# A change to a kernel

A Trainium2 kernel in raw Bass. Each change is traced through the code before it is run; then its result is given, and at the end why.

## The inputs

The reference program's inputs, by name, type and shape:

~~~text
x: float32 [1, 2048, 256]
ctx_1024: float32 [1, 1601, 256]
L0_xattn_w_q: float32 [256, 256]
L0_xattn_b_q: float32 [256]
L0_xattn_w_k: float32 [256, 256]
L0_xattn_b_k: float32 [256]
L0_xattn_w_v: float32 [256, 256]
L0_xattn_b_v: float32 [256]
L0_xattn_w_o: float32 [256, 256]
L0_xattn_b_o: float32 [256]
L0_ffn_wq: float32 [256, 256]
L0_ffn_wk: float32 [256, 256]
L0_ffn_wv: float32 [256, 256]
L0_ffn_wo: float32 [256, 256]
L0_ffn_w_router: float32 [256, 8]
L0_ffn_wg: float32 [8, 256, 704]
L0_ffn_wu: float32 [8, 256, 704]
L0_ffn_wd: float32 [8, 704, 256]
L0_ffn_g1: float32 [256]
L0_ffn_g2: float32 [256]
L1_xattn_Wq: float32 [256, 256]
L1_xattn_Wkv: float32 [256, 512]
L1_xattn_Wout: float32 [256, 256]
L1_xattn_bout: float32 [256]
L1_ffn_router_w: float32 [8, 256]
L1_ffn_router_b: float32 [8]
L1_ffn_w1: float32 [8, 256, 1024]
L1_ffn_b1: float32 [8, 1024]
L1_ffn_w2: float32 [8, 1024, 256]
L1_ffn_b2: float32 [8, 256]
L1_ffn_gamma: float32 [256]
L1_ffn_beta: float32 [256]
~~~

## The kernel

This version passes the check below. Parts that the changes do not touch are left out, as marked.

~~~python
from contextlib import ExitStack
import concourse.bass as bass
from concourse import mybir
ALU = mybir.AluOpType
ACT = mybir.ActivationFunctionType
F32 = mybir.dt.float32
BF16 = mybir.dt.bfloat16
AX_X = mybir.AxisListType.X
P = 128
S = 2048
C = 1601
D = 256
H = 16
DK = D // H
KH = D // P
NT = S // P
NC = -(-C // P)
QB = 512
NB = S // QB
SPB = QB // P
G = 4
NG = H // G
VW = 32
E = 8
# ... lines 25 to 27 left out
SCALE = DK ** -0.5
# ... lines 29 to 32 left out
PEAK_ROW = 6 * DK
SCORE_ROWS = PEAK_ROW + 3
# ... lines 35 to 40 left out
def build(nc, a, out):
    with ExitStack() as ctx:
# ... lines 43 to 51 left out
        X = sb("X", [P, NT, D])
        XN = sb("XN", [P, NT, D])
        identity = sb("identity", [P, P])
        identity16 = sb("identity16", [P, P], BF16)
        mask_qk = sb("mask_qk", [P, P], BF16)
# ... lines 57 to 63 left out
        COL = {"q0": 0, "k0": 1, "g1": 2, "g2": 3}
        ARENA = 43000
        arena = sb("arena", [P, ARENA])
        PS = ctx.enter_context(nc.psum_tensor("PS", [P, 8, QB], F32))
        def carver():
            at = [0]
            def take(*shape, dt=F32):
# ... lines 71 to 74 left out
                part = arena[:, at[0]:at[0] + words]
                at[0] += words
                assert at[0] <= ARENA, at[0]
# ... lines 78 to 81 left out
        WEIGHTS = {"q0": D, "k0": D, "v0": D, "o0": D, "q1": D, "q1_turned": D, "k1": D, "k1_turned": D, "v1": D,
                   "o1": D, "q2": D, "kv2": 2 * D, "o2": D, "router": E}
        class Weights:
            def __init__(self, take, *names):
                self.at = {name: take(KH, WEIGHTS[name]) for name in names}
                self.landed = sem("weights_landed")
            def __getitem__(self, name):
                return self.at[name]
            def sp(self, eng):
                for name, dst in self.at.items():
                    eng.dma_start(dst, a[f"w_{name}"].rearrange("(k p) n -> p k n", p=P)).then_inc(self.landed, 16)
            def wait(self, eng):
                eng.wait_ge(self.landed, 16 * len(self.at))
        q_parts = [scratch(f"q_parts{i}", (3, D, S), BF16) for i in range(3)]
        k_parts_ctx = {i: scratch(f"k_parts_ctx{i}", (3, D, C), BF16) for i in (0, 2)}
# ... lines 97 to 101 left out
        class Setup:
# ... lines 103 to 113 left out
            def act(self, eng):
                pass
            def pe(self, eng):
                pass
            def dve(self, eng):
                eng.wait_ge(self.loaded, 16 * 5)
                eng.tensor_copy(identity16[:], identity[:])
                eng.tensor_copy(mask_qk[:], self.masks[:, 0, :])
# ... lines 122 to 125 left out
        class Turn:
            def __init__(self, sources, dst, gain=None):
                self.sources, self.dst, self.gain = sources, dst, gain
                self.turned, self.copied = sem("turn_turned"), sem("turn_copied")
                self.jobs = [(b, half) for b in range(0, len(sources), SPB) for half in range(KH)]
            def pe(self, eng):
                for n, (b, half) in enumerate(self.jobs):
                    if n >= 2:
                        eng.wait_ge(self.copied, n - 1)
                    for i, (src, r) in enumerate(self.sources[b:b + SPB]):
# ... lines 136 to 138 left out
            def act(self, eng):
                for n, (b, half) in enumerate(self.jobs):
                    w = sum(r for _, r in self.sources[b:b + SPB])
                    eng.wait_ge(self.turned, n + 1)
                    scale = 1.0 if self.gain is None else self.gain[:, half:half + 1]
                    eng.activation(self.dst[:, half, b * P:b * P + w], PS[:, n % 2, 0:w], ACT.Identity,
                                   scale=scale).then_inc(self.copied, 1)
        class Project:
            def __init__(self, take, src, jobs, value_jobs, cos=None, sin=None):
                self.src, self.jobs, self.value_jobs, self.cos, self.sin = src, jobs, value_jobs, cos, sin
                self.full = take(4, QB)
                self.parts = take(4, 3, QB, dt=BF16)
                self.values = take(2 * H, VW).rearrange("p (s h) w -> p s h w", s=2)
                self.values_set = sem("project_values_set")
                self.rope = take(2, QB) if cos is not None else None
# ... lines 154 to 164 left out
                self.steps = max(len(jobs), len(value_jobs))
            def pe(self, eng):
                for n in range(self.steps):
                    if n < len(self.jobs):
                        j = self.jobs[n]
                        if n >= 3:
                            eng.wait_ge(self.full_ready, n - 2)
                        for bank, w in ((n % 3, j["w"]), (3 + n % 3, j.get("turned"))):
                            if w is None:
# ... lines 174 to 179 left out
                    if n < len(self.value_jobs):
# ... lines 181 to 184 left out
                        for k in range(KH):
                            last = eng.matmul(dst, self.src[:, k, v["c0"]:v["c0"] + r], v["w"][:, k, :],
                                              start=(k == 0), stop=(k == KH - 1 and v["bias"] is None))
                        if v["bias"] is not None:
                            last = eng.matmul(dst, ones[0:1, 0:r], v["bias"], start=False, stop=True)
                        last.then_inc(self.value_projected, 1)
            def act(self, eng):
                eng.wait_ge(self.values_set, 2)
                for n in range(max(self.steps, len(self.jobs) + 1)):
                    if n < len(self.jobs):
                        j = self.jobs[n]
# ... lines 196 to 198 left out
                        eng.activation(self.parts[:, n % 4, 0, 0:j["n"]], self.full[:, n % 4, 0:j["n"]],
                                       ACT.Copy).then_inc(self.high_ready, 1)
                    if 1 <= n <= len(self.jobs):
                        m = n - 1
                        w = self.jobs[m]["n"]
                        eng.wait_ge(self.rest_ready, m + 1)
                        eng.activation(self.parts[:, m % 4, 1, 0:w], self.full[:, m % 4, 0:w],
# ... lines 206 to 214 left out
            def dve(self, eng):
                turned = 0
                for n in range(len(self.jobs) + 2):
                    if n < len(self.jobs):
                        j = self.jobs[n]
# ... lines 220 to 223 left out
                        if j.get("turned") is not None:
# ... lines 225 to 236 left out
                        elif j.get("bias") is not None:
# ... lines 238 to 242 left out
                    if 1 <= n <= len(self.jobs):
                        m = n - 1
                        w = self.jobs[m]["n"]
                        eng.wait_ge(self.high_ready, m + 1)
                        eng.tensor_tensor(self.full[:, m % 4, 0:w], self.full[:, m % 4, 0:w],
                                          self.parts[:, m % 4, 0, 0:w], ALU.subtract).then_inc(self.rest_ready, 1)
                    if n >= 2:
                        m = n - 2
                        w = self.jobs[m]["n"]
                        eng.wait_ge(self.middle_ready, m + 1)
                        eng.tensor_tensor(self.parts[:, m % 4, 2, 0:w], self.full[:, m % 4, 0:w],
                                          self.parts[:, m % 4, 1, 0:w], ALU.subtract).then_inc(self.low_ready, 1)
# ... lines 255 to 258 left out
            def sp(self, eng):
                for n in range(self.steps):
# ... lines 261 to 267 left out
                    if n < len(self.jobs):
                        j = self.jobs[n]
                        eng.wait_ge(self.low_ready, n + 1)
                        dst = j["dst"][:, j["half"] * P:(j["half"] + 1) * P, j["c0"]:j["c0"] + j["n"]]
                        eng.dma_start(dst.rearrange("a p c -> p a c"),
                                      self.parts[:, n % 4, :, 0:j["n"]]).then_inc(self.parts_stored[n % 4], 16)
                for i in range(4):
                    eng.wait_ge(self.parts_stored[i], 16 * len(range(i, len(self.jobs), 4)))
                for i in range(2):
                    eng.wait_ge(self.value_stored[i], 16 * len(range(i, len(self.value_jobs), 2)))
        def feature_jobs(w, dst, width, scale=1.0, bias=None, turned=None):
            return [dict(w=w, turned=turned, bias=None if bias is None else bias[:, half:half + 1], scale=scale,
                         dst=dst, half=half, c0=c0, n=min(QB, width - c0))
                    for c0 in range(0, width, QB) for half in range(KH)]
        def value_jobs(w, dst, width, bias=None):
            return [dict(w=w, bias=bias, dst=dst, c0=c0, rows=min(P, width - c0)) for c0 in range(0, width, P)]
        class Context:
            def __init__(self):
# ... lines 286 to 289 left out
                self.turn = Turn([(self.rows[:, t], min(P, C - t * P)) for t in range(NC)], turned)
                self.weights = weights = Weights(take, "k0", "v0", "kv2")
                kv2 = weights["kv2"]
                self.project = Project(
                    take, turned,
                    feature_jobs(weights["k0"], k_parts_ctx[0], C, bias=cols[:, COL["k0"], :])
                    + feature_jobs(kv2[:, :, 0:D], k_parts_ctx[2], C),
                    value_jobs(weights["v0"], v_ctx[0], C, bias=rows[:, ROW["v0"], :])
                    + value_jobs(kv2[:, :, D:2 * D], v_ctx[2], C))
            def sp(self, eng):
                full = C // P
                eng.dma_start(self.rows[:, 0:full, :], a["ctx"][0:full * P, :].rearrange("(t p) d -> p t d", p=P)
                              ).then_inc(self.loaded, 16)
                eng.dma_start(self.rows[0:C - full * P, full, :], a["ctx"][full * P:C, :]).then_inc(self.loaded, 16)
                self.weights.sp(eng)
                self.project.sp(eng)
            def pe(self, eng):
                eng.wait_ge(self.loaded, 32)
                self.turn.pe(eng)
                eng.wait_ge(self.turn.copied, len(self.turn.jobs))
# ... lines 310 to 318 left out
        class Normalize:
# ... lines 320 to 331 left out
            def dve(self, eng):
                steps = 0
                if self.layer:
                    eng.tensor_reduce(stats[:, 0, :], self.x, AX_X, ALU.add).then_inc(self.step, 1)
# ... lines 336 to 339 left out
                    steps = 2
                for n in range(self.rounds):
                    is_rms = self.rms and n == self.rounds - 1
                    eng.wait_ge(self.squared, n + 1)
                    eng.tensor_reduce(stats[:, 2, :], self.squares, AX_X, ALU.add).then_inc(self.step, 1)
                    steps += 1
                    eng.wait_ge(self.step, steps)
# ... lines 347 to 351 left out
            def act(self, eng):
                for n in range(self.rounds):
                    if n == 0 and self.layer:
                        eng.wait_ge(self.centred, 1)
                    elif n:
# ... lines 357 to 362 left out
        class Prepare:
            def __init__(self, i):
# ... lines 365 to 372 left out
                self.weights = weights = Weights(take, *(("q0",), ("q1", "q1_turned", "k1", "k1_turned", "v1"),
                                                         ("q2", "kv2"))[i])
                if i == 0:
                    jobs, values_of = feature_jobs(weights["q0"], q_parts[0], S, SCALE, cols[:, COL["q0"], :]), []
                    self.project = Project(take, turned, jobs, values_of)
                elif i == 1:
                    self.tables = take(2, S)
                    self.tables_loaded = sem("prep1_tables_loaded")
                    jobs = (feature_jobs(weights["q1"], q_parts[1], S, SCALE, turned=weights["q1_turned"])
                            + feature_jobs(weights["k1"], k_parts_own[1], S, turned=weights["k1_turned"]))
                    self.project = Project(take, turned, jobs, value_jobs(weights["v1"], v_own[1], S),
                                           cos=self.tables[:, 0], sin=self.tables[:, 1])
                else:
                    jobs = (feature_jobs(weights["q2"], q_parts[2], S, SCALE)
                            + feature_jobs(weights["kv2"][:, :, 0:D], k_parts_own[2], S))
                    self.project = Project(take, turned, jobs,
                                           value_jobs(weights["kv2"][:, :, D:2 * D], v_own[2], S))
            def sp(self, eng):
                self.weights.sp(eng)
                if self.tables_loaded is not None:
                    eng.dma_start(self.tables, a["rope"].rearrange("m p s -> p m s")).then_inc(self.tables_loaded, 16)
                self.project.sp(eng)
            def pe(self, eng):
                eng.wait_ge(self.norm.done, self.norm.rounds)
                self.turn.pe(eng)
                eng.wait_ge(self.turn.copied, len(self.turn.jobs))
# ... lines 399 to 404 left out
            def dve(self, eng):
                self.norm.dve(eng)
                if self.tables_loaded is not None:
# ... lines 408 to 412 left out
        class Attention:
            BLOCKS = 2 * NB
            def __init__(self, i, has_ctx, has_own):
                self.i, self.has_ctx, self.has_own = i, has_ctx, has_own
                name = "attention"
                self.own0 = C + C % 2 if has_ctx else 0
                self.keys = self.own0 + (S if has_own else 0)
                self.nctx = NC if has_ctx else 0
                self.nv = self.nctx + (NT if has_own else 0)
                take = carver()
                self.k = [take(G, self.keys, dt=BF16) for _ in range(2)]
                self.v = [take(self.nv, G, VW) for _ in range(2)]
                self.q = [take(G, QB, dt=BF16) for _ in range(NB)]
                self.probs = [[take(2, QB) for _ in range(2)] for _ in range(2)]
                self.sums = [take(QB) for _ in range(2)]
                self.attended = XN[:] if i != 1 else take(NT, D)
                self.peaks = take(SPB * G, 8)
                self.peak = take(3, SPB * G)
                self.peak_parts = take(P // (SPB * G), SPB * G, dt=BF16)
                self.peak_rows = take(P, dt=BF16)
                self.inverse = take(SPB, G)
                self.kv_landed = [sem(f"{name}_kv_landed{i}") for i in range(2)]
                self.q_landed = [sem(f"{name}_q_landed{i}") for i in range(NB)]
                self.ones_set = sem(f"{name}_ones_set")
                self.ring_ready = sem(f"{name}_ring_ready")
                self.ring_read = sem(f"{name}_ring_read")
                self.peaks_split = sem(f"{name}_peaks_split")
                self.peaks_copied = sem(f"{name}_peaks_copied")
                self.peaks_landed = sem(f"{name}_peaks_landed")
                self.scores_ready = sem(f"{name}_scores_ready")
                self.probs_ready = sem(f"{name}_probs_ready")
                self.probs_used = sem(f"{name}_probs_used")
                self.sums_copied = sem(f"{name}_sums_copied")
# ... lines 446 to 483 stand in the diff
                        yield what, n, x, start
                        start += 1
                    else:
                        yield what, n, x, None
            def ring_bank(self, r):
# ... lines 489 to 516 stand in the diff
                    for t in range(SPB * (b + 1)):
                        units.append((self.own0 + t * P, P, self.nctx + t, max(0, t - SPB * b) * P, t >= SPB * b))
                return units
            def before(self, n, of):
                return sum(len(of[m % NB]) for m in range(n))
            def attended_count(self, it, n):
                return it * self.units_loop + self.before(n + 1, self.units) + 2
# ... lines 524 to 530 stand in the diff
                            kv = 16 * self.kv_loads
# ... lines 532 to 539 stand in the diff
                    last.then_inc(self.ring_ready, 1)
                def turn_peaks(it, n, r):
                    eng.wait_ge(self.peaks_split, it * self.BLOCKS + n + 1)
                    eng.wait_ge(self.ring_read, it * self.ring_loop + r + 1)
                    eng.transpose(PS[:, self.ring_bank(r), :].bitcast(BF16)[:, 0:P],
                                  self.peak_parts[:, :, :].rearrange("p a b -> p (a b)"),
                                  identity16[:]).then_inc(self.ring_ready, 1)
                def scores(it, n, u, pair):
                    b, par = n % NB, n // NB
                    count = self.before(n, self.units) + u
                    k0, r, _, q0, masked = self.units[b][u]
                    if u == 0 and pair == 0:
                        eng.wait_ge(self.peaks_landed, it * (16 * self.BLOCKS) + 16 * (n + 1))
                    eng.wait_ge(self.probs_ready, it * (2 * self.units_loop) + 2 * count + pair + 1)
                    for h in range(2):
                        j = 2 * pair + h
                        last = eng.matmul(PS[0:r, j, q0:QB], self.k[par][0:SCORE_ROWS, j, k0:k0 + r],
                                          self.q[b][0:SCORE_ROWS, j, q0:QB], start=True, stop=not masked)
                        if masked:
                            last = eng.matmul(PS[:, j, q0:q0 + P], identity16[:], mask_kq[:], start=False, stop=True)
                    last.then_inc(self.scores_ready, 1)
                def attend(it, n, u):
                    b, par = n % NB, n // NB
                    count = self.before(n, self.units) + u
                    _, r, t, q0, _ = self.units[b][u]
                    eng.wait_ge(self.probs_ready, it * (2 * self.units_loop) + 2 * count + 4)
                    if u == 0:
                        eng.wait_ge(self.sums_copied, it * self.BLOCKS + n + 1)
                    for j in range(G):
                        last = eng.matmul(PS[VW * j:VW * (j + 1), 6, q0:QB], self.v[par][0:r, t, j, :],
                                          self.probs[count % 2][j // 2][0:r, j % 2, q0:QB],
                                          start=(u == 0), stop=(u == len(self.units[b]) - 1))
                    last.then_inc(self.probs_used, 1)
                def turn_sums(it, n, r):
                    eng.wait_ge(self.sums_copied, it * self.BLOCKS + n + 2)
                    eng.wait_ge(self.ring_read, it * self.ring_loop + r + 1)
                    for s in range(SPB):
                        last = eng.transpose(PS[:, self.ring_bank(r), s * P:(s + 1) * P],
                                             self.sums[n % 2][:, s * P:(s + 1) * P], identity[:])
                    last.then_inc(self.ring_ready, 1)
                def do(it, steps, start):
                    for what, n, x, r in self.walk(steps, start):
                        if what == "piece":
                            piece(it, n, x, r)
                        elif what == "peaks":
                            turn_peaks(it, n, r)
                        elif what == "sums":
                            turn_sums(it, n, r)
                        elif what == "scores":
                            scores(it, n, *x)
                        else:
                            attend(it, n, x)
                eng.sem_inc(self.probs_used, 2)
                eng.wait_ge(self.ones_set, 2)
                do(0, self.first, 0)
                with eng.Fori(0, NG // 2) as it:
                    do(it, self.steps, self.ring_first)
            def act(self, eng):
                eng.sem_inc(self.probs_ready, 2)
                with eng.Fori(0, NG // 2) as it:
                    count = 0
                    for n in range(self.BLOCKS):
                        for _, r, _, q0, _ in self.units[n % NB]:
                            eng.wait_ge(self.probs_used, it * self.units_loop + count + 1)
                            for pair in range(2):
                                eng.wait_ge(self.scores_ready, it * (2 * self.units_loop) + 2 * count + pair + 1)
                                eng.activation(self.probs[count % 2][pair][0:r, :, q0:QB],
                                               PS[0:r, 2 * pair:2 * pair + 2, q0:QB], ACT.Exp
                                               ).then_inc(self.probs_ready, 1)
                            count += 1
            def dve(self, eng):
                LINKS = 5 * self.BLOCKS
                links = [0]
                def link(it, ins):
                    links[0] += 1
# ... lines 615 to 626 stand in the diff
                    for s in range(SPB):
                        last = eng.tensor_reduce(self.peak[:, 0, :].rearrange("p (j s) -> p j s", j=G)[:, :, s],
                                                 self.peaks[:, G * s:G * (s + 1), 0:self.banks(n % NB, s)], AX_X,
                                                 ALU.max, negate=True)
                    link(it, last)
                    link(it, eng.tensor_copy(self.peak_parts[:, 0, :], self.peak[:, 0, :]))
                    link(it, eng.tensor_tensor(self.peak[:, 1, :], self.peak[:, 0, :], self.peak_parts[:, 0, :],
                                               ALU.subtract))
                    link(it, eng.tensor_copy(self.peak_parts[:, 1, :], self.peak[:, 1, :]))
                    eng.tensor_tensor(self.peak_parts[:, 2, :], self.peak[:, 1, :], self.peak_parts[:, 1, :],
                                      ALU.subtract).then_inc(self.peaks_split, 1)
                def copy_peaks(it, n, r):
                    eng.wait_ge(self.ring_ready, it * self.ring_loop + r + 1)
                    if n:
                        eng.wait_ge(self.peaks_landed, it * (16 * self.BLOCKS) + 16 * n)
                    rows48 = 3 * SPB * G
                    eng.tensor_copy(self.peak_rows[0:rows48, :],
                                    PS[0:rows48, self.ring_bank(r), :].bitcast(BF16)[:, 0:P]
                                    ).then_inc(self.peaks_copied, 1)
                    eng.wait_ge(self.peaks_copied, it * self.BLOCKS + n + 1)
                    eng.sem_inc(self.ring_read, 1)
                def copy_sums(it, n):
                    eng.wait_ge(self.probs_used, self.attended_count(it, n))
                    eng.tensor_copy(self.sums[n % 2], PS[:, 6, :]).then_inc(self.sums_copied, 1)
                def divide(it, n, r):
                    b, group = n % NB, n // NB
                    eng.wait_ge(self.ring_ready, it * self.ring_loop + r + 1)
                    turned = PS[:, self.ring_bank(r), :].rearrange("p (s j d) -> p s j d", s=SPB, j=G)
                    link(it, eng.reciprocal(self.inverse, turned[:, :, :, DK]))
                    dst = self.attended[:, SPB * b:SPB * (b + 1), bass.ds(it * (2 * G * DK) + group * (G * DK), G * DK)]
                    eng.tensor_tensor(dst.rearrange("p s (j d) -> p s j d", j=G), turned[:, :, :, 0:DK],
                                      self.inverse.unsqueeze(3).to_broadcast([P, SPB, G, DK]),
                                      ALU.mult).then_inc(self.ring_read, 1)
                def do(it, steps, start):
                    for what, n, x, r in self.walk(steps, start):
                        if what == "piece":
                            piece(it, n, x, r)
                            if x == len(self.pieces[n % NB]) - 1:
                                split_peaks(it, n, r)
                        elif what == "peaks":
                            copy_peaks(it, n, r)
                        elif what == "sums":
                            divide(it, n, r)
                        elif what == "attend" and x == len(self.units[n % NB]) - 1:
                            copy_sums(it, n)
                eng.sem_inc(self.ring_read, 3)
                eng.sem_inc(self.sums_copied, 1)
                link(0, eng.memset(self.peak_parts, 0.0))
                for par in range(2):
                    eng.memset(self.k[par][PEAK_ROW:SCORE_ROWS, :, :], 1.0).then_inc(self.ones_set, 1)
                do(0, self.first, 0)
                before = links[0]
                with eng.Fori(0, NG // 2) as it:
# ... lines 680 to 686 stand in the diff
            def sp(self, eng):
                i, GD = self.i, G * DK
                def load_group(par, group):
                    done, n = self.kv_landed[par], 0
                    for own, src, c0, w in ((False, k_parts_ctx.get(i), 0, C), (True, k_parts_own.get(i), self.own0, S)):
                        if not (self.has_own if own else self.has_ctx):
                            continue
                        for slot, part in enumerate(K_PARTS):
                            eng.dma_start(self.k[par][slot * DK:(slot + 1) * DK, :, c0:c0 + w],
                                          src[part, bass.ds(group * GD, GD), :].rearrange("(j d) c -> d j c", d=DK)
                                          ).then_inc(done, 16)
                            n += 1
                    cols_of = bass.ds(group * (G * VW), G * VW)
                    if self.has_ctx:
                        full = C // P
                        eng.dma_start(self.v[par][:, 0:full].rearrange("p t j w -> p t (j w)"),
                                      v_ctx[i][0:full * P, cols_of].rearrange("(t p) w -> p t w", p=P)).then_inc(done, 16)
                        eng.dma_start(self.v[par][0:C - full * P, full].rearrange("p j w -> p (j w)"),
                                      v_ctx[i][full * P:C, cols_of]).then_inc(done, 16)
                        n += 2
                    if self.has_own:
                        eng.dma_start(self.v[par][:, self.nctx:self.nv].rearrange("p t j w -> p t (j w)"),
                                      v_own[i][:, cols_of].rearrange("(t p) w -> p t w", p=P)).then_inc(done, 16)
                        n += 1
                    assert n == self.kv_loads, (n, self.kv_loads)
                def load_queries(b, group):
                    for slot, part in enumerate(Q_PARTS):
# ... lines 714 to 734 stand in the diff
                            load_group(second, it * (-2) + 2 + second)
                loops = NG // 2
                for b in range(NB):
# ... lines 738 to 744 stand in the diff
                take = carver()
                if i == 1:
                    take(ARENA - KH * S - KH * D)
                self.turned = take(KH, S)
                self.weights = Weights(take, f"o{i}")
                self.w = self.weights[f"o{i}"]
                self.turn = Turn([(attended[:, t], P) for t in range(NT)], self.turned)
                self.projected, self.added = sem("out_projected"), sem("out_added")
            def pe(self, eng):
                self.turn.pe(eng)
                eng.wait_ge(self.turn.copied, len(self.turn.jobs))
                self.weights.wait(eng)
                for n in range(NT // 2):
                    if n >= 4:
                        eng.wait_ge(self.added, n - 3)
                    for h in range(2):
                        t, dst = 2 * n + h, PS[:, 2 + n % 4, h * D:(h + 1) * D]
                        for k in range(KH):
                            last = eng.matmul(dst, self.turned[:, k, t * P:(t + 1) * P], self.w[:, k, :],
                                              start=(k == 0), stop=(k == KH - 1 and self.bias is None))
                        if self.bias is not None:
# ... lines 766 to 777 left out
            def pool(self, eng):
                pass
        class Experts:
            FT = -(-F0 // P)
            FC = F0 // 2
            BLOCKS = 2 * S // P + E - 1
            K = BLOCKS + 1
            def __init__(self):
# ... lines 786 to 790 left out
                def reuse(n):
                    used[0] += n
                    assert used[0] <= NT * D
                    return normed[:, used[0] - n:used[0]]
                self.x_in = [reuse(D) for _ in range(2)]
                self.x_turned = [dims(reuse(KH * P), KH, P) for _ in range(2)]
                self.silu = [reuse(self.FC) for _ in range(2)]
                self.hidden = [reuse(F0) for _ in range(2)]
                self.hidden_turned = [take(self.FT, P) for _ in range(2)]
                self.y = [take(D) for _ in range(2)]
                self.weights = Weights(take, "router")
                self.share = [take(NT) for _ in range(2)]
# ... lines 803 to 808 left out
                at = [0]
                def part(n):
                    at[0] += n
                    assert at[0] <= NT * D
                    return words[:, at[0] - n:at[0]]
                self.grid = [part(E * NT * NT) for _ in range(1)][0]
                self.by_expert = [part(NT * E) for _ in range(9)]
                self.few = [part(E) for _ in range(5)]
                self.row = [part(NT) for _ in range(2)]
# ... lines 818 to 847 left out
            def sp(self, eng):
# ... lines 849 to 855 left out
                for e in range(E):
                    for g, src in enumerate((a["wg"], a["wu"])):
                        at = (e * 2 + g) * KH
                        eng.dma_start(self.gate_up[:, at:at + KH, :],
# ... lines 860 to 877 left out
                with eng.Fori(0, (self.BLOCKS - 1) // 2) as it:
# ... lines 879 to 883 left out
                store(self.BLOCKS - 1, (self.BLOCKS - 1) % 2)
            def pool(self, eng):
# ... lines 886 to 893 left out
                for par in range(2):
                    eng.wait_ge(self.y_stored[par], 16 * (1 + len(range(par, self.BLOCKS, 2))))
# ... lines 896 to 902 left out
            def pe(self, eng):
# ... lines 904 to 906 left out
                eng.wait_ge(self.turn.copied, len(self.turn.jobs))
# ... lines 908 to 923 left out
                def turn_x(k, par, first=0):
                    eng.wait_ge(self.x_landed[par], first)
# ... lines 926 to 965 left out
                with eng.Fori(0, (self.BLOCKS - 1) // 2) as it:
# ... lines 967 to 974 left out
                k = self.BLOCKS - 1
                turn_hidden(k, k % 2)
                mix(k, k % 2, expert_of(k))
            def act(self, eng):
# ... lines 979 to 1001 left out
                with eng.Fori(0, (self.BLOCKS - 1) // 2) as it:
# ... lines 1003 to 1007 left out
                copy_hidden(self.BLOCKS - 1, (self.BLOCKS - 1) % 2)
            def dve(self, eng):
# ... lines 1010 to 1023 left out
                shifted, powers, probs, rank, chosen, share, first, second, place = [
# ... lines 1025 to 1027 left out
                at = 0
                consts = []
                for n in (E * E, NT * NT, NT, self.K):
                    consts.append(self.constants[:, at:at + n])
                    at += n
# ... lines 1033 to 1038 left out
                link(eng.tensor_reduce(total, logits, AX_X, ALU.max))
                eng.tensor_tensor(shifted, logits, over_experts(total), ALU.subtract).then_inc(self.shifted, 1)
                eng.wait_ge(self.route_exp, 1)
                link(eng.tensor_reduce(other_total, powers, AX_X, ALU.add))
# ... lines 1043 to 1055 left out
                link(eng.tensor_reduce(rank, better, AX_X, ALU.add))
# ... lines 1057 to 1059 left out
                link(eng.tensor_reduce(other_total, share, AX_X, ALU.add))
# ... lines 1061 to 1063 left out
                link(eng.tensor_reduce(rank, better, AX_X, ALU.add))
                link(eng.tensor_scalar(rank, rank, 0.5, None, ALU.is_lt))
                link(eng.tensor_tensor(first, rank, chosen, ALU.mult))
                link(eng.tensor_tensor(second, chosen, first, ALU.subtract))
# ... lines 1068 to 1070 left out
                link(eng.tensor_reduce(rows_in, counts, AX_X, ALU.add))
# ... lines 1072 to 1074 left out
                link(eng.tensor_reduce(shifted.rearrange("p t e -> p e t"), tiles, AX_X, ALU.add))
# ... lines 1076 to 1078 left out
                link(eng.tensor_reduce(blocks_in, filled, AX_X, ALU.add))
                before = self.grid[:, 0:E * E].rearrange("p (e o) -> p e o", e=E)
                link(eng.tensor_tensor(before, blocks_in.unsqueeze(1).to_broadcast([P, E, E]), earlier, ALU.mult))
                link(eng.tensor_reduce(block_start, before, AX_X, ALU.add))
# ... lines 1083 to 1087 left out
                link(eng.tensor_reduce(number, ended, AX_X, ALU.add))
# ... lines 1089 to 1092 left out
                for c, which in enumerate((first, second)):
                    link(eng.tensor_tensor(powers, which, share, ALU.mult))
                    link(eng.tensor_reduce(self.share[c], powers, AX_X, ALU.add))
                    link(eng.tensor_tensor(powers, which, place, ALU.mult))
                    link(eng.tensor_reduce(total, powers, AX_X, ALU.add))
# ... lines 1098 to 1121 left out
                with eng.Fori(0, (self.BLOCKS - 1) // 2) as it:
# ... lines 1123 to 1128 left out
                copy_y(self.BLOCKS - 1, (self.BLOCKS - 1) % 2, 16 * (1 + (self.BLOCKS - 1) // 2))
# ... lines 1130 to 1137 left out
        class FeedForward:
            FT = F1 // P
            PER_PASS = 2 * FT
            def __init__(self):
# ... lines 1142 to 1149 left out
                self.hidden = [take(self.FT, QB) for _ in range(2)]
# ... lines 1151 to 1174 left out
            def pe(self, eng):
                eng.wait_ge(self.norm.done, 1)
                self.turn.pe(eng)
                eng.wait_ge(self.turn.copied, len(self.turn.jobs))
# ... lines 1179 to 1191 left out
                with eng.Fori(0, NB // 2) as it:
                    for x in range(2):
                        for f in range(self.FT):
                            count = x * self.FT + f
                            eng.wait_ge(self.activated, it * self.PER_PASS + count + 1)
                            for k in range(KH):
                                last = eng.matmul(PS[:, count % 4, :], self.w1[:, k, f * P:(f + 1) * P],
                                                  self.turned[:, k, bass.ds(it * (2 * QB) + x * QB, QB)],
# ... lines 1200 to 1219 left out
            def dve(self, eng):
# ... lines 1221 to 1230 left out
                eng.wait_ge(self.added, 2 + 2 * NB)
# ... lines 1232 to 1253 left out
        for stage in stages:
            with nc.Block() as block:
                @block.sync
                def _(eng):
                    stage.sp(eng)
                @block.scalar
                def _(eng):
                    stage.act(eng)
                @block.tensor
                def _(eng):
                    stage.pe(eng)
                @block.vector
                def _(eng):
                    stage.dve(eng)
                @block.gpsimd
                def _(eng):
                    stage.pool(eng)
            nc.all_engine_barrier(sems_to_clear=stage_semaphores)
def kernel(**inputs):
# ... lines 1273 to 1278 left out
    def column(v):
# ... lines 1280 to 1314 left out
~~~

## The check

Each version is built for the chip and then run in the instruction-level simulator with its race detector on. The run must end, and the outputs must be finite and agree with the reference within bounds. A version can fail by a data race, a semaphore race, a deadlock, NaN or inf, wrong values, a read of memory that it has not written, or a refusal by the build. The simulator fills memory that was never written with NaN and refuses most reads of bytes that still belong to an earlier tile. The race detector takes semaphore waits and drains, with what follows from them, as order. Queue order serves between TensorE's matmuls and transposes, except in the row-tile case below; on another engine it does not order a compute instruction's write after an earlier compute instruction's read, whatever the distance. It also counts as data races, when nothing orders them, two engines on one PSUM bank and 32-partition quadrant, reads included; two matmuls from different row tiles of one tiling mode into one bank and quadrant; and two Pool instructions in which different Q7 cores both read or both write the same 16 partitions, the cores being counted from each operand's start partition. A wait on an engine's compute instruction covers its earlier compute instructions. Most reads of SBUF or PSUM bytes last written under another tensor's name are refused, padding included.

## Change 1, to the kernel above

~~~diff
--- before.py
+++ after.py
@@ -446,38 +446,91 @@
                 self.chain = sem(f"{name}_chain")
                 self.plan()
             RING = (4, 5, 7)
+            LOOK = 3
             def plan(self):
                 self.pieces = [self.pieces_of(b) for b in range(NB)]
                 self.units = [self.units_of(b) for b in range(NB)]
                 while (2 * sum(map(len, self.pieces)) + 2 * self.BLOCKS) % len(self.RING):
-                    self.pieces[0].append(min(self.pieces[0], key=lambda x: sum(w for _, _, w, _ in x[3])))
+                    self.pieces[0].append(min(self.pieces[0], key=self.width))
                 self.units_loop = 2 * sum(map(len, self.units))
                 assert self.units_loop % 2 == 0
-                self.first = [("piece", 0, k) for k in range(len(self.pieces[0]))] + [("peaks", 0, 0)]
-                self.steps, last = [], None
-                for n in range(self.BLOCKS):
-                    nu, np = len(self.units[n % NB]), len(self.pieces[(n + 1) % NB])
-                    until, k = 4 * max(nu - 3, 1), 0
-                    for u in range(nu):
-                        for spot in range(4):
-                            if spot < 2:
-                                self.steps.append(("scores", n, (u, spot)))
-                            elif spot == 2 and last is not None:
-                                self.steps.append(("attend", *last))
-                            while k < np and k * until < (4 * u + spot + 1) * np:
-                                self.steps.append(("piece", n + 1, k))
-                                k += 1
-                        if n and u == 1:
-                            self.steps.append(("sums", n - 1, 0))
-                        if u == max(nu - 2, 1):
-                            assert k == np
-                            self.steps.append(("peaks", n + 1, 0))
-                        last = (n, u)
-                self.steps += [("attend", *last), ("sums", self.BLOCKS - 1, 0)]
+                jobs = [(what, n, k) for n in range(2 * self.BLOCKS)
+                        for what, k in [("piece", k) for k in range(len(self.pieces[n % NB]))] + [("peaks", 0)]]
+                a_pass = sum(n < self.BLOCKS for _, n, _ in jobs)
+                least = len(self.pieces[0]) + 1
+                most = sum(len(self.pieces[n]) + 1 for n in range(self.LOOK))
+                _, lead = min((self.lay_out(jobs, lead, a_pass)[0], lead) for lead in range(least, most))
+                _, self.first, self.steps = self.lay_out(jobs, lead, a_pass)
                 in_ring = ("piece", "peaks", "sums")
                 self.ring_first = len(self.first)
                 self.ring_loop = sum(x[0] in in_ring for x in self.steps)
                 assert self.ring_loop % len(self.RING) == 0
+            def lay_out(self, jobs, lead, a_pass):
+                column, fixed, word = 1 / 2.4, 66, 1.04
+                tensor = vector = 0.0
+                read = [0.0] * len(self.RING)
+                steps, at = [], 0
+                def job(what, n, k):
+                    nonlocal tensor, vector
+                    steps.append((what, n, k))
+                    tensor = max(tensor, read[-len(self.RING)])
+                    if what == "piece":
+                        width = self.width(self.pieces[n % NB][k])
+                        tensor += column * width
+                        vector = max(vector, tensor + 100) + fixed + word * width
+                        if k == len(self.pieces[n % NB]) - 1:
+                            vector += 1000
+                    elif what == "peaks":
+                        tensor = max(tensor, vector if steps[-2][:2] == ("piece", n) else tensor) + 60
+                        vector = max(vector, tensor + 100) + 300
+                    else:
+                        tensor += 900
+                        vector = max(vector, tensor + 100) + 400
+                    read.append(vector)
+                def next_jobs(block, forced):
+                    nonlocal at
+                    while at < lead + a_pass:
+                        what, n, k = jobs[at]
+                        if not (forced and n <= block):
+                            if n > block + self.LOOK - 1 or read[-len(self.RING)] > tensor:
+                                return
+                            if what == "peaks" and vector > tensor + 1200:
+                                return
+                        job(what, n, k)
+                        at += 1
+                while at < lead:
+                    job(*jobs[at])
+                    at += 1
+                first, last = len(steps), None
+                start = tensor
+                for n in range(self.BLOCKS):
+                    nu = len(self.units[n % NB])
+                    for u in range(nu):
+                        q0 = self.units[n % NB][u][3]
+                        if u == 0:
+                            next_jobs(n, True)
+                        for spot in range(3):
+                            if spot < 2:
+                                steps.append(("scores", n, (u, spot)))
+                                tensor += 2 * column * (QB - q0)
+                            elif last is not None:
+                                steps.append(("attend", *last))
+                                tensor += 4 * column * (QB - q0)
+                                if u == 0:
+                                    vector = max(vector, tensor) + fixed + word * QB
+                            if u == 1 and spot == 2:
+                                job("sums", n - 1, 0) if n else None
+                            next_jobs(n + 1 if u >= nu - 2 else n, u >= nu - 2 and spot == 1)
+                        last = (n, u)
+                steps += [("attend", *last), ("sums", self.BLOCKS - 1, 0)]
+                while at < lead + a_pass:
+                    job(*jobs[at])
+                    at += 1
+                time = start + (NG // 2) * (max(tensor, vector) - start)
+                return time, steps[:first], steps[first:]
+            @staticmethod
+            def width(piece):
+                return sum(w for _, _, _, w, _ in piece[4])
             def walk(self, steps, start):
                 for what, n, x in steps:
                     if what in ("piece", "peaks", "sums"):
@@ -489,28 +542,32 @@
                 return self.RING[r % len(self.RING)]
             def pieces_of(self, b):
                 found = []
-                for j in range(G):
-                    for s in range(SPB):
-                        runs = [(0, C, None)] if self.has_ctx else []
-                        if self.has_own:
-                            own = (SPB * b + s) * P
-                            if own:
-                                runs.append((self.own0, own, None))
-                            runs.append((self.own0 + own, P, 0))
-                        banks, at = [[]], 0
-                        for k0, n, m in runs:
-                            while n:
-                                if at == QB:
-                                    banks.append([])
-                                    at = 0
-                                w = min(n, QB - at)
-                                banks[-1].append((at, k0, w, m))
-                                at, k0, n = at + w, k0 + w, n - w
-                                m = None if m is None else m + w
-                        found += [(j, s, c, parts) for c, parts in enumerate(banks)]
+                for s in range(SPB):
+                    runs = [(0, C, None)] if self.has_ctx else []
+                    if self.has_own:
+                        own = (SPB * b + s) * P
+                        if own:
+                            runs.append((self.own0, own, None))
+                        runs.append((self.own0 + own, P, 0))
+                    banks, at = [[]], 0
+                    for k0, n, m in runs:
+                        while n:
+                            if at == QB:
+                                banks.append([])
+                                at = 0
+                            w = min(n, QB - at)
+                            banks[-1].append((at, k0, w, m))
+                            at, k0, n = at + w, k0 + w, n - w
+                            m = None if m is None else m + w
+                    for c, parts in enumerate(banks):
+                        heads = min(QB // at, G) if c == len(banks) - 1 else 1
+                        for j in range(0, G, heads):
+                            heads = min(heads, G - j)
+                            found.append((j, heads, s, c, [(j + h, h * at + x, k0, w, m)
+                                                           for h in range(heads) for x, k0, w, m in parts]))
                 return found
             def banks(self, b, s):
-                return 1 + max(c for _, t, c, _ in self.pieces[b] if t == s)
+                return 1 + max(c for _, _, t, c, _ in self.pieces[b] if t == s)
             def units_of(self, b):
                 units = [(t * P, min(P, C - t * P), t, 0, False) for t in range(self.nctx)]
                 if self.has_own:
@@ -524,7 +581,7 @@
             def pe(self, eng):
                 def piece(it, n, k, r):
                     b, par = n % NB, n // NB % 2
-                    j, s, _, parts = self.pieces[b][k]
+                    _, _, s, _, parts = self.pieces[b][k]
                     if k == 0:
                         eng.wait_ge(self.q_landed[b], it * (2 * 96) + 96 * (n // NB + 1))
                         if b == 0:
@@ -532,8 +589,8 @@
                             eng.wait_ge(self.kv_landed[par], it * kv + kv * (1 + n // self.BLOCKS))
                     eng.wait_ge(self.ring_read, it * self.ring_loop + r + 1)
                     todo = [(at, w, self.q[b][0:PEAK_ROW, j, s * P:(s + 1) * P],
-                             self.k[par][0:PEAK_ROW, j, k0:k0 + w]) for at, k0, w, _ in parts]
-                    todo += [(at, w, identity16[:], mask_qk[:, m:m + w]) for at, _, w, m in parts if m is not None]
+                             self.k[par][0:PEAK_ROW, j, k0:k0 + w]) for j, at, k0, w, _ in parts]
+                    todo += [(at, w, identity16[:], mask_qk[:, m:m + w]) for _, at, _, w, m in parts if m is not None]
                     for x, (at, w, lhs, rhs) in enumerate(todo):
                         last = eng.matmul(PS[:, self.ring_bank(r), at:at + w], lhs, rhs, start=(x == 0),
                                           stop=(x == len(todo) - 1))
@@ -615,12 +672,13 @@
                     ins.then_inc(self.chain, 1)
                     eng.wait_ge(self.chain, it * LINKS + links[0])
                 def piece(it, n, k, r):
-                    j, s, c, parts = self.pieces[n % NB][k]
-                    width = parts[-1][0] + parts[-1][2]
+                    j, heads, s, c, parts = self.pieces[n % NB][k]
+                    width = self.width(self.pieces[n % NB][k])
                     eng.wait_ge(self.ring_ready, it * self.ring_loop + r + 1)
                     if self.pieces[n % NB].index(self.pieces[n % NB][k]) < k:
                         eng.wait_ge(self.ring_read, it * self.ring_loop + r + 3)
-                    eng.tensor_reduce(self.peaks[:, G * s + j, c:c + 1], PS[:, self.ring_bank(r), 0:width], AX_X,
+                    eng.tensor_reduce(self.peaks[:, G * s + j:G * s + j + heads, c],
+                                      PS[:, self.ring_bank(r), 0:width].rearrange("p (j k) -> p j k", j=heads), AX_X,
                                       ALU.max).then_inc(self.ring_read, 1)
                 def split_peaks(it, n, r):
                     eng.wait_ge(self.ring_read, it * self.ring_loop + r + 4)
@@ -680,7 +738,20 @@
                     do(it, self.steps, self.ring_first)
                 assert links[0] - before == LINKS, links[0]
             def pool(self, eng):
-                pass
+                def store_peaks(it, n):
+                    eng.wait_ge(self.peaks_copied, it * self.BLOCKS + n + 1)
+                    b = n % NB
+                    eng.dma_start(self.q[b][PEAK_ROW:SCORE_ROWS].rearrange("p j (s c) -> p (j s) c", s=SPB),
+                                  self.peak_rows[0:3 * SPB * G, :]).then_inc(self.peaks_landed, 16)
+                def do(it, steps):
+                    for what, n, _ in steps:
+                        if what == "peaks":
+                            store_peaks(it, n)
+                do(0, self.first)
+                with eng.Fori(0, NG // 2) as it:
+                    do(it, self.steps)
+                early = sum(what == "peaks" for what, _, _ in self.first)
+                eng.wait_ge(self.peaks_landed, 16 * (early + NG // 2 * self.BLOCKS))
             @property
             def kv_loads(self):
                 return (6 + 2) * self.has_ctx + (6 + 1) * self.has_own
@@ -714,21 +785,14 @@
                         eng.dma_start(self.q[b][slot * DK:(slot + 1) * DK, :, :],
                                       q_parts[i][part, bass.ds(group * GD, GD), b * QB:(b + 1) * QB]
                                       .rearrange("(j d) c -> d j c", d=DK)).then_inc(self.q_landed[b], 16)
-                def store_peaks(it, n):
-                    eng.wait_ge(self.peaks_copied, it * self.BLOCKS + n + 1)
-                    b = n % NB
-                    eng.dma_start(self.q[b][PEAK_ROW:SCORE_ROWS].rearrange("p j (s c) -> p (j s) c", s=SPB),
-                                  self.peak_rows[0:3 * SPB * G, :]).then_inc(self.peaks_landed, 16)
                 load_queries(0, 0)
                 load_group(0, 0)
                 for b in range(1, NB):
                     load_queries(b, 0)
                 load_group(1, 1)
-                store_peaks(0, 0)
                 with eng.Fori(0, NG // 2) as it:
                     for n in range(self.BLOCKS):
                         b, second = n % NB, n // NB
-                        store_peaks(it, n + 1)
                         eng.wait_ge(self.probs_used, self.attended_count(it, n))
                         load_queries(b, it * 2 + 1 if not second else it * (-2) + 2)
                         if b == NB - 1:
@@ -738,7 +802,6 @@
                     eng.wait_ge(self.q_landed[b], 96 * (1 + 2 * loops))
                 for par in range(2):
                     eng.wait_ge(self.kv_landed[par], 16 * self.kv_loads * (1 + loops))
-                eng.wait_ge(self.peaks_landed, 16 * (1 + loops * self.BLOCKS))
         class Output:
             def __init__(self, i, attended, residual, dst, bias):
                 self.bias, self.residual, self.dst = bias, residual, dst
~~~

### Trace

1. Hunks in order.
   - `plan`/`lay_out`/`width`: adds `LOOK = 3`. A greedy model now builds `self.first` and `self.steps`, and `lead` jobs run before the loop.
   - `pieces_of`/`banks`: pieces become `(j, heads, s, c, parts)`. The last bank of a row packs several heads.
   - PE `piece`: the head index now comes from each part. It touches PSUM banks 4, 5, 7, plus `q` and `k`.
   - DVE `piece`: one reduce writes `heads` entries of `peaks`.
   - `pool`: takes over `store_peaks`, which reads `peak_rows`, writes `q[b][96:99]` and increments `peaks_landed`, with a final wait.
   - `sp`: loses the same stores and the same final wait.

2. Packing is traced for the self stage (own keys only, b=0).
   - s=0: `at`=128, `heads`=min(4,4)=4, one piece, parts at columns 0, 128, 256, 384.
   - s=1: `at`=256, two pieces at j=0 and j=2. s=2: `at`=384, four pieces. s=3: `at`=512, four pieces. The total is 11.
   - With the context, s=0 is 1601+128=1729: three full banks and 193 columns. The tail gets heads=2, offsets 0 and 193, ending at 386.
   - A heads value of 3 would give j=0 and 3, trimmed by `min(heads, G - j)`. Nothing passes column 512.

3. Do two heads in one bank disturb each other's accumulation? `start=(x == 0)` marks one matmul per bank. The PSUM page says this clears the bits of the whole bank in the written quadrants, and that a later unflagged matmul overwrites where a bit is clear. Head 1's columns are therefore overwritten. The mask matmuls come after all score matmuls and add. Every product has 128 output rows, so all quadrants agree.

4. The reduce: `width` sums element 3 of each part, the `w`, giving heads·at. `rearrange("p (j k) -> p j k", j=heads)` divides evenly. The output `self.peaks[:, G * s + j:G * s + j + heads, c]` is [P, heads] and the input [P, heads, k] with X reduced, the shape relation `split_peaks` also has. VectorE may read PSUM and write fp32 to SBUF. `banks` unpacks `t, c` from positions 2 and 3, and every (j, c) of a row is written before the split reads it.

5. Ring arithmetic. Context only: 52 pieces a block, 2·208+16=432, divisible by 3. Own only: 11+27+43+59=140, so 296, and two duplicates make 300. Both: 63+79+95+111=348, so 712, and one duplicate makes 714. `ring_loop` is `a_pass` + 8 sums, the same number. A duplicate waits `ring_read` at r+3, which is item r-1 complete, so its repeated write is ordered.

6. Does every `scores(n, 0)` find its peaks earlier in the list? `next_jobs(n, True)` at u=0 and the forced call at `u >= nu - 2 and spot == 1` emit every job up to that block. `lead` ≥ `len(self.pieces[0]) + 1` includes the peaks of block 0, so a pass ending at `lead + a_pass` always includes block 8's peaks. The splits per pass are 8, so `LINKS` = 5·8 still holds.

7. Can a piece run too far ahead and deadlock on `q_landed`? `n > block + self.LOOK - 1` allows n+2 in mid-block and n+3 in the last two units. Block n+3 uses the slot of n-1, reloaded after attend(n-1, last), which is placed at block n, u=0, spot 2. The shortest block has 4 units, so the n+3 jobs start at u=2, later on PE. At n=7 the limit is 10: `it*192 + 96*(10//4+1)` asks for 288 at it=0, and slot 2 was loaded for group 0, after block 2 and after block 6. At the last pass it asks 192+288=480, equal to 96·(1+2·2).

8. The k buffers: block 8 waits `kv*(1+1)` on par 0, reloaded after block 3. Block 12 is never reached, since the jobs end before block 11. `load_group` overwrites par 0 only after attend(3, last), and all pieces and scores of blocks 0 to 3 precede that on PE.

9. The pool store: n=0 comes from `self.first`, then n counts up to early+7 in a pass. The next pass begins at n=early with it=1, threshold 8+early+1, so it is continuous. DVE's `copy_peaks` waits `16 * n` before overwriting `peak_rows`, so one store is in flight and sixteen increments mean one landing. This meets the DMA page's warning about two transfers on one semaphore. The destination's old readers, scores(n-4), precede the transpose on PE, and the chain transpose, `ring_ready`, `peaks_copied`, store orders them. A plain copy from the gpsimd queue is legal. The removed SP waits have their counterpart in pool's `16 * (early + 2*8)`.

10. Look-ahead on the shared peak buffers. Pieces of n+1 overwrite `peaks` after `split_peaks(n)`, whose reduces are covered by `link(it, last)`. `peak_parts` is rewritten only after a `ring_ready` of pieces issued after the transpose of n. `self.peak` rows are rewritten after a chain wait. All close.

11. `self.inverse` is the less obvious one: `divide` ends with a `tensor_tensor` reading it and no chain wait, and the next `reciprocal` writes it. Queue order does not serve on VectorE. The former list put a peaks copy between two divides. Can the new list put two `sums` close together?
    - The next divide waits `ring_ready` of r, and PE waited there for item r-3. Two ring items between the sums suffice, or any split link or peaks copy.
    - While jobs remain, the limit rises each block and eligible pieces follow, so the sums come close together only on job exhaustion.
    - Context only: DVE needs about 32 µs a block against about 34 µs on PE. Seven blocks gain perhaps 15 pieces, some four units of block 7's 13. The sums of block 6 stand at u=1, with tens of pieces after.
    - Both: about 211 µs of DVE against 222 µs of PE for half a pass, and blocks 4 to 6 lose ground. Exhaustion falls in mid block 7 or later.
    - Own only: the two are about equal, and the search favours a larger `lead` where DVE would idle at the end, since lead costs once and saves twice.
    - In each case pieces stand between the sums. The estimate is not an exact run of `lay_out`, but the margin is wide.

12. Order of waits for deadlock: PE and DVE walk the same list. `turn_sums(n-1)` now follows attend(n, 0), which already waits `sums_copied` n+1, so its own threshold n+1 is met. DVE's `copy_sums` waits for an attend earlier in the list. Pool only follows `peaks_copied`. No cycle appears.

13. Names: `at`, `tensor` and `vector` are nonlocal and initialised. `read` starts with three zeros. `steps[-2]` at a peaks job always has a predecessor. Every turn of `next_jobs` returns or advances.

14. The riskiest access is the reciprocal's write of `inverse` across consecutive divides, closed by `eng.wait_ge(self.ring_ready, it * self.ring_loop + r + 1)` with the pieces in between. The look-ahead on `q` closes on `q_landed`. No fault was found, and the forecast is a pass, with the remaining doubt on the exact greedy list.

Verdict before the run: it passes the check (chance of passing: 82 in 100).

### Result

The version failed with a semaphore race.

~~~text
SemaphoreRace: Pool (I-15110) drains, which waits for semaphore $138 attention_peaks_landed to reach 560, the software DGE's count for the DMAs it queued on it, but the semaphore is at 288 after being decremented or cleared without a dma_reset: on hardware Pool is still waiting (dma_reset the semaphore before clearing it).
~~~

## Trying a fix

The message says that Pool's drain waits for `peaks_landed` to reach 560, the software DGE's count, while the semaphore stands at 288. Each attention stage adds `16 * (early + NG // 2 * self.BLOCKS)`: 288 is 16·18, so `early` is 2, and the other 272 is 16·17, likely an earlier stage with `early` 1. All instances use the name `attention_peaks_landed`; `sems_to_clear=stage_semaphores` likely zeroes it between stages, but the count stays. Moving `store_peaks` to `pool` set this off. One repair is to take these stores off the software DGE without blocking the look-ahead. SP can issue them if it walks `self.first` and `self.steps`, loading at each block's last attend; the former fixed order could not. No other printed Pool lines issue a DMA.

~~~diff
--- before.py
+++ after.py
@@ -739,18 +739,5 @@
                 assert links[0] - before == LINKS, links[0]
             def pool(self, eng):
-                def store_peaks(it, n):
-                    eng.wait_ge(self.peaks_copied, it * self.BLOCKS + n + 1)
-                    b = n % NB
-                    eng.dma_start(self.q[b][PEAK_ROW:SCORE_ROWS].rearrange("p j (s c) -> p (j s) c", s=SPB),
-                                  self.peak_rows[0:3 * SPB * G, :]).then_inc(self.peaks_landed, 16)
-                def do(it, steps):
-                    for what, n, _ in steps:
-                        if what == "peaks":
-                            store_peaks(it, n)
-                do(0, self.first)
-                with eng.Fori(0, NG // 2) as it:
-                    do(it, self.steps)
-                early = sum(what == "peaks" for what, _, _ in self.first)
-                eng.wait_ge(self.peaks_landed, 16 * (early + NG // 2 * self.BLOCKS))
+                pass
             @property
             def kv_loads(self):
@@ -791,11 +778,22 @@
                     load_queries(b, 0)
                 load_group(1, 1)
+                def store_peaks(it, n):
+                    eng.wait_ge(self.peaks_copied, it * self.BLOCKS + n + 1)
+                    b = n % NB
+                    eng.dma_start(self.q[b][PEAK_ROW:SCORE_ROWS].rearrange("p j (s c) -> p (j s) c", s=SPB),
+                                  self.peak_rows[0:3 * SPB * G, :]).then_inc(self.peaks_landed, 16)
+                def do(it, steps):
+                    for what, n, x in steps:
+                        if what == "peaks":
+                            store_peaks(it, n)
+                        elif what == "attend" and x == len(self.units[n % NB]) - 1:
+                            b, second = n % NB, n // NB
+                            eng.wait_ge(self.probs_used, self.attended_count(it, n))
+                            load_queries(b, it * 2 + 1 if not second else it * (-2) + 2)
+                            if b == NB - 1:
+                                load_group(second, it * (-2) + 2 + second)
+                do(0, self.first)
                 with eng.Fori(0, NG // 2) as it:
-                    for n in range(self.BLOCKS):
-                        b, second = n % NB, n // NB
-                        eng.wait_ge(self.probs_used, self.attended_count(it, n))
-                        load_queries(b, it * 2 + 1 if not second else it * (-2) + 2)
-                        if b == NB - 1:
-                            load_group(second, it * (-2) + 2 + second)
+                    do(it, self.steps)
                 loops = NG // 2
                 for b in range(NB):
@@ -803,4 +801,6 @@
                 for par in range(2):
                     eng.wait_ge(self.kv_landed[par], 16 * self.kv_loads * (1 + loops))
+                early = sum(what == "peaks" for what, _, _ in self.first)
+                eng.wait_ge(self.peaks_landed, 16 * (early + loops * self.BLOCKS))
         class Output:
             def __init__(self, i, attended, residual, dst, bias):
~~~

Attention no longer queues a DMA through Pool, so its drain has no software count on `peaks_landed`. The new risk is a cycle on SP between stores and loads. SP now follows the same list as TensorE and VectorE, and every wait looks to an earlier entry; pieces of block n+3 come after the last attend of n-1. Waits, thresholds and final count stay as before. The doubt left is a fault in an attention stage that the failed run never reached. Chance of passing: 86 in 100.

The patched version passed the check.

The patched version passed, which confirms that queuing the stores through SP instead of Pool removes the fault; it was not run on a chip. The patch cures it and keeps the look-ahead and the packed pieces. It gives up the separate queue: on SP a peak store can again stand behind a wait for attended blocks. That an earlier stage had `early` 1, and that the clear zeroes `peaks_landed`, the try marked as likely.

## Why change 1 failed

The message supplies the deciding rule: the software DGE keeps its own count of DMAs queued on a semaphore, Pool's drain waits for that count, and a clear without `dma_reset` leaves the count standing. Before the change SP issued these stores, which is HWDGE by the Trainium skill's DMA page, so Pool queued nothing on the shared, cleared semaphore. The message says that on hardware Pool would still be waiting, a hang (not run).

The trace in hindsight. Step 9 stopped short. Its sum `16 * (early + NG // 2 * self.BLOCKS)` is right within one stage, and it wrote "A plain copy from the gpsimd queue is legal." Legality of the copy was taken as equivalence of the two queues. No step followed `peaks_landed` past the stage's end. Step 12's "Pool only follows `peaks_copied`" also missed a wait: by the message, Pool's drain waits on `peaks_landed`.

Three printed facts would have shown where to look: `name = "attention"` without the stage index, `sems_to_clear=stage_semaphores` after every block, and the DMA moving from `sp` to `pool`, from HWDGE to SWDGE. The drain's count itself comes from the message.

Step 14's forecast of a pass was wrong, and it ranked the `inverse` reuse as the riskiest access, which was not where the version failed. Step 11 rested on a timing estimate, not on the list; the patched version keeps that plan and those divides, and passed. The recounted piece and ring totals of steps 2 and 5 hold.

To carry over. When a DMA is issued from the gpsimd queue, newly moved there or not, follow its completion semaphore across stages: a clear or decrement without `dma_reset` leaves the software DGE's count ahead of the semaphore, even if every explicit wait adds up.
